# A change to a kernel

A Trainium2 kernel in Tile. Each change is traced through the code before it is run; then its result is given, and at the end why.

## The kernel

This version passes the check below. Parts that the changes do not touch are left out, as marked.

~~~python
from collections import defaultdict
from contextlib import ExitStack
from functools import partial
from types import SimpleNamespace
import concourse.bass as bass
import concourse.tile as tile
from concourse import mybir
from concourse._compat import with_exitstack
F32 = mybir.dt.float32
AF = mybir.ActivationFunctionType
ALU = mybir.AluOpType
AX = mybir.AxisListType
PSUM = bass.MemoryType.PSUM
DRAM = bass.MemoryType.DRAM
P = 128
T = 512
DG = 32
# ... lines 18 to 23 stand in the diff
    nc = tc.nc
    x = a["x"]
    B, C, H, W = x.shape
    L = H * W
    NCH = L // T
    DI = a["mlp_w1T"].shape[1]
    NH = DI // P
    NS = (a["x_wT"].shape[1] - a["dt_wT"].shape[0]) // 2
    NG = NS // SQ
    ND = P // DG
    R = a["dt_wT"].shape[0]
    NX = R + 2 * NS
    KC = a["conv_wT"].shape[0]
    HALO = KC - 1
    WF = W // 2 + 1
# ... lines 39 to 44 stand in the diff
        eng = (nc.sync, nc.scalar)[loads[0] % 2]
        loads[0] += 1
        eng.dma_start(out=t, in_=src)
        return t
    def col(name):
        n = a[name].shape[0] // P
        return const(name, [P, n], a[name].rearrange("(j p) -> p j", p=P))
    w1 = const("w1", [P, DI], a["mlp_w1T"])
    b1 = col("mlp_b1")
    w2 = const("w2", [P, NH, C], a["mlp_w2T"].rearrange("(j p) c -> p j c", p=P))
    b2 = col("mlp_b2")
    win = const("win", [P, 2 * DI], a["in_wT"])
    cb = col("conv_b")
    wx = const("wx", [P, NH, NX], a["x_wT"].rearrange("(j p) r -> p j r", p=P))
    wdt = const("wdt", [R, DI], a["dt_wT"])
    bdt = col("dt_b")
    alog = const("alog", [P, NH * NG * ND], a["alog_q"])
    sel = const("sel", [P, DG], a["c_sel"])
    dvec = col("D")
    wo = const("wo", [P, NH, C], a["out_wT"].rearrange("(j p) c -> p j c", p=P))
    gnw = col("gn_w")
    gnb = col("gn_b")
    ident = const("ident", [P, P], a["c_ident"])
    g0 = const("g0", [P, P], a["c_g0"])
    g1 = const("g1", [P, P], a["c_g1"])
    gam = col("gn_gamma")
    bet = col("gn_beta")
    wagg = const("wagg", [P, 2, C], a["agg_wT"].rearrange("(j p) o -> p j o", p=P))
    bagg = col("agg_b")
    wwg = const("wwg", [P, NF], a["wg_wT"])
    bwg = const("bwg", [P, NF], a["wg_b"].partition_broadcast(P))
    resw = const("resw", [P, 1], a["residual_weight"].partition_broadcast(P))
    eps = cpool.tile([P, 1], F32, tag="eps", name="eps")
    nc.vector.memset(eps, EPS)
    ones = cpool.tile([P, P], F32, tag="ones", name="ones")
    nc.vector.memset(ones, 1.0)
    amat = cpool.tile([P, NH * NG * ND], F32, tag="amat", name="amat")
    nc.scalar.activation(amat, alog, AF.Exp)
    nc.vector.tensor_scalar_mul(amat, amat, -1.0)
    diag = cpool.tile([P, NH, P], F32, tag="diag", name="diag")
    for j in range(NH):
        nc.vector.tensor_scalar_mul(diag[:, j, :], ident, dvec[:, j : j + 1])
    wck = cpool.tile([P, KC, DI], F32, tag="wck", name="wck")
    with tc.tile_pool(name="taps", bufs=1) as taps:
        cwb = taps.tile([P, KC, DI], F32, tag="cwb", name="cwb")
        nc.sync.dma_start(out=cwb, in_=a["conv_wT"].partition_broadcast(P))
        for t in range(KC):
            nc.vector.tensor_mul(wck[:, t, :], win[:, 0:DI], cwb[:, t, :])
    weff0 = cpool.tile([P, C], F32, tag="weff0", name="weff0")
    nc.vector.tensor_scalar_mul(weff0, wagg[:, 0, :], gam[:, 0:1])
    nc.vector.scalar_tensor_tensor(weff0, wagg[:, 1, :], gam[:, 1:2], weff0, ALU.mult, ALU.add)
    bias0 = cpool.tile([P, 1], F32, tag="bias0", name="bias0")
    wts = [cpool.tile([P, NF], F32, tag=f"wts{b}", name=f"wts{b}") for b in range(B)]
# ... lines 98 to 103 stand in the diff
def block0(tc, s):
    nc, B, NCH, NH, NS, NG, ND, R, NX, KC, HALO, C, L, NF, DI = (
        s.nc, s.B, s.NCH, s.NH, s.NS, s.NG, s.ND, s.R, s.NX, s.KC, s.HALO, s.C, s.L, s.NF, s.DI,
    )
    NT = T // P
    with ExitStack() as ctx:
        def pool(name, bufs, **kw):
            return ctx.enter_context(tc.tile_pool(name=name, bufs=bufs, **kw))
        p1 = pool("p1", 1)
        p2 = pool("p2", 2)
# ... lines 114 to 133 stand in the diff
            b, i = divmod(k, NCH)
            d = st[k] = {}
            ps = {}
            def load():
                xt = d["xt"] = p1.tile([P, T], F32, tag="xt", name=f"xt_{k}")
                nc.sync.dma_start(out=xt, in_=s.xflat[b, :, i * T : (i + 1) * T])
            def h1_mm():
                for j in range(NH):
                    ps["h", j] = psum(f"h1_{k}_{j}")
                    nc.tensor.matmul(ps["h", j], s.w1[:, j * P : (j + 1) * P], d["xt"], start=True, stop=True)
            def h1_act():
                d["h1"] = p1.tile([P, NH, T], F32, tag="hd", name=f"h1_{k}")
                for j in range(NH):
                    nc.scalar.activation(d["h1"][:, j, :], ps["h", j], AF.Relu, bias=s.b1[:, j : j + 1])
            def xm_mm():
                ps["xm"] = psum(f"xm_{k}")
                for j in range(NH):
                    nc.tensor.matmul(ps["xm"], s.w2[:, j, :], d["h1"][:, j, :], start=j == 0, stop=j == NH - 1)
            def xm_act():
                xm = d["xm"] = p2.tile([P, HALO + T], F32, tag="xm", name=f"xm_{k}")
                if i == 0:
                    nc.vector.memset(xm[:, 0:HALO], 0.0)
                else:
                    nc.scalar.copy(xm[:, 0:HALO], st[k - 1]["xm"][:, T : T + HALO])
                nc.scalar.activation(xm[:, HALO:], ps["xm"], AF.Identity, bias=s.b2)
            def z_mm():
                for j in range(NH):
                    ps["z", j] = psum(f"z_{k}_{j}")
                    w = s.win[:, DI + j * P : DI + (j + 1) * P]
                    nc.tensor.matmul(ps["z", j], w, d["xm"][:, HALO:], start=True, stop=True)
            def z_act():
                d["zs"] = p2.tile([P, NH, T], F32, tag="zs", name=f"zs_{k}", bufs=3)
                for j in range(NH):
                    nc.scalar.copy(d["zs"][:, j, :], ps["z", j])
            def cv_mm(j):
                ps["cv", j] = psum(f"cv_{k}_{j}")
                for t in range(KC):
                    w = s.wck[:, t, j * P : (j + 1) * P]
                    nc.tensor.matmul(ps["cv", j], w, d["xm"][:, t : t + T], start=t == 0, stop=t == KC - 1)
            def silu_act():
                u = d["u"] = p2.tile([P, NH, T], F32, tag="u", name=f"u_{k}")
                for j in range(NH):
# ... lines 176 to 182 stand in the diff
                    )
            def xd_act():
                xd = d["xd"] = p2.tile([NX, T], F32, tag="xd", name=f"xd_{k}")
                nc.scalar.copy(xd, ps["xd"][0:NX, :])
                bc = d["bc"] = dbc.tile([2, NS, T], F32, tag="bc", name=f"bc_{k}")
                nc.sync.dma_start(out=bc.rearrange("q s t -> (q s) t"), in_=xd[R:NX, :])
            def bc_load():
                for q, tag in enumerate("BC"):
                    t = d[tag] = p2.tile([P, NG - 1 + q, T], F32, tag=f"r{tag}", name=f"r{tag}_{k}")
                    for g in range(1 - q, NG):
                        rows = d["bc"][q, g * SQ : (g + 1) * SQ, :]
                        nc.sync.dma_start(out=t[:, g - 1 + q, :], in_=rows.partition_broadcast(DG))
            def dt_mm():
                for j in range(NH):
                    ps["dt", j] = psum(f"dt_{k}_{j}")
                    nc.tensor.matmul(
                        ps["dt", j], s.wdt[:, j * P : (j + 1) * P], d["xd"][0:R, :], start=True, stop=True
                    )
            def dt_act():
                delta = d["delta"] = p1.tile([P, NH, T], F32, tag="hd", name=f"delta_{k}")
                d["dd"] = dbc.tile([2, DI, T], F32, tag="dd", name=f"dd_{k}")
                for j in range(NH):
                    nc.scalar.activation(delta[:, j, :], ps["dt", j], AF.Softplus, bias=s.bdt[:, j : j + 1])
                for j in range(NH):
                    nc.sync.dma_start(out=d["dd"][0, j * P : (j + 1) * P, :], in_=delta[:, j, :])
            def xd_turn():
                ps["xt"] = turned(f"xdt_{k}")
                for t in range(NT):
                    nc.tensor.transpose(ps["xt"][:, t, 0:NX], d["xd"][:, t * P : (t + 1) * P], s.ident[0:NX, 0:NX])
            def xd_turn_act():
                d["xdt"] = p1.tile([P, NT, NX], F32, tag="xdt", name=f"xdt_{k}")
                nc.scalar.copy(d["xdt"], ps["xt"][:, :, 0:NX])
            def du_turn(h):
                ps["dut"] = turned(f"dut_{k}_{h}")
                for t in range(2):
                    for j in range(NH):
                        at = (2 * h + t) * P
                        nc.tensor.transpose(
                            ps["dut"][:, 2 * t + j, :], d["du"][:, j, at : at + P], s.ident
                        )
            def bt_act(h, n0, n1):
                if h == n0 == 0:
                    d["bt"] = p2.tile([P, NT, NH * ND, DG, SQ], F32, tag="bt", name=f"bt_{k}")
                for n in range(n0, n1):
                    t, q = divmod(n, SQ)
                    src = ps["dut"][:, 2 * t : 2 * t + 2, :].rearrange("p j (g d) -> p (j g) d", d=DG)
                    nc.scalar.activation(
                        d["bt"][:, 2 * h + t, :, :, q], src, AF.Copy, scale=d["xdt"][:, 2 * h + t, R + q : R + q + 1]
                    )
            def du_pool(j):
# ... lines 233 to 235 left out
                nc.gpsimd.tensor_tensor(du, d["delta"][:, j, :], d["u"][:, j, :], ALU.mult)
                nc.sync.dma_start(out=d["dd"][1, j * P : (j + 1) * P, :], in_=du)
            def rep_load(j):
                for q, tag in enumerate(("delta", "du")):
                    t = d[tag, j] = p2.tile([P, ND, T], F32, tag=f"r{tag}", name=f"r{tag}_{k}_{j}")
# ... lines 241 to 243 left out
            return [
                (-9, "pe", load), (-7, "pe", h1_mm), (-6, "act", h1_act), (-5, "pe", xm_mm), (-4, "act", xm_act),
                (-3, "pe", z_mm), (-1, "act", z_act), (0, "pe", partial(cv_mm, 0)), (1, "pe", partial(cv_mm, 1)),
                (2, "act", silu_act), (3, "pe", xd_mm), (4, "act", xd_act), (5, "pe", dt_mm), (5, "pe", xd_turn),
                (5, "act", bc_load), (6, "act", dt_act), (7, "act", xd_turn_act), (7, "pool", partial(du_pool, 0)),
                (7, "pool", partial(du_pool, 1)), (8, "pe", partial(du_turn, 0)), (9, "act", partial(rep_load, 0)),
                (8, "pool", partial(bt_act, 0, 0, 1)), (9, "act", partial(bt_act, 0, 1, 5)),
                (10, "act", partial(bt_act, 0, 5, 8)), (11, "pe", partial(du_turn, 1)),
                (11, "pool", partial(bt_act, 1, 0, 1)), (12, "act", partial(bt_act, 1, 1, 2)),
                (13, "act", partial(bt_act, 1, 2, 5)), (14, "act", partial(bt_act, 1, 5, 8)),
                (16, "pe", partial(rep_load, 1)),
            ]
        def turned(n):
            return pst.tile([P, NT, P], F32, tag="pt", name=f"pt_{n}")
        def norming(k):
            return k >= NCH and 2 <= k % NCH < 2 + NCH // 2
        def place(r, p):
            return (p - r) % ND
        def dbu(u):
# ... lines 263 to 265 left out
            hb = d["hb", j, r] = hpool.tile([P, ND, T], F32, tag="hb", name=f"hb_{k}_{j}_{r}")
            p = 1
            while p < NG:
                m = place(r, p)
                n = min(NG - p, ND - m)
                nc.gpsimd.tensor_tensor(
                    hb[:, p : p + n, :], d["du", j][:, m : m + n, :], d["B"][:, p - 1 : p - 1 + n, :], ALU.mult
                )
                p += n
        def pair(n):
            k, r = divmod(n, NP)
# ... lines 277 to 279 left out
        def dbu_turn(n):
            k, j, r, p = pair(n)
            d = st[k]
            if p == 0:
                b = d["b0"] = psd.tile([P, T], F32, tag="b0", name=f"b0_{k}_{j}_{r}")
# ... lines 285 to 287 left out
        def exps(n):
            k, j, r, p = pair(n)
            d = st[k]
            if p:
                da = psd.tile([P, 2, T], F32, tag="da", name=f"da_{k}_{j}_{r}_{p}")
                d["da", p] = [da[:, 0, :], da[:, 1, :]]
                d["h", j, r] = da
            else:
                d["da", p] = [
                    p2.tile([P, T], F32, tag="da", name=f"da0_{k}_{j}_{r}"),
                    psd.tile([P, T], F32, tag="da1", name=f"da1_{k}_{j}_{r}"),
                ]
            for q in range(2):
                m = place(r, p + q)
                c = (j * NG + p + q) * ND + m
                nc.scalar.activation(d["da", p][q], d["delta", j][:, m, :], AF.Exp, scale=s.amat[:, c : c + 1])
        def scans(n):
# ... lines 305 to 307 left out
            das = d.pop(("da", p))
            ps = d.pop(("h", j, r)) if p else None
            dve = p > 0 and not ((k % 2 or norming(k)) and j == 1 and r == 2)
            last = d["last", j, r, p] = tiny.tile([P, 2], F32, tag=f"st{j}_{r}_{p}", name=f"st_{k}_{j}_{r}_{p}")
            h = ps if dve else p2.tile([P, 2, T], F32, tag="h", name=f"h_{k}_{j}_{r}_{p}")
            for q in range(2):
                b = hb[:, q, :] if p + q else d.pop("b0")
                init = 0.0 if k % NCH == 0 else st[k - 1]["last", j, r, p][:, q : q + 1]
                nc.vector.tensor_tensor_scan(h[:, q, :], das[q], b, init, ALU.mult, ALU.add)
            eng = nc.vector if dve else nc.gpsimd
            eng.tensor_tensor(hb, h, d["C"][:, p : p + 2, :], ALU.mult)
            nc.scalar.copy(last, h[:, :, T - 1])
        def sums(u):
            k, r = divmod(u, NH * NG)
            j, r = divmod(r, NG)
            d = st[k]
            if r == 0:
                y = d["y", j] = psy.tile([P, T], F32, tag="y", name=f"y_{k}_{j}")
                nc.tensor.matmul(y, s.diag[:, j, :], d["u"][:, j, :], start=True, stop=False)
            y = d["y", j]
            for p in range(ND):
                m = place(r, p)
                nc.tensor.matmul(
                    y[m * DG : (m + 1) * DG, :], s.sel, d["hb", j, r][:, p, :], start=False, stop=r == NG - 1
                )
        def post(k):
            b, i = divmod(k, NCH)
            d = st[k]
            def gate(j):
                nc.vector.tensor_mul(d["zs"][:, j, :], d["zs"][:, j, :], d["y", j])
            def o_mm():
                d["po"] = psum(f"o_{k}")
                for j in range(NH):
# ... lines 341 to 348 stand in the diff
            def o_stats():
                nc.vector.bn_stats(stats[b][:, i, :], d["o"])
                st.pop(k - 1, None)
            return [
# ... lines 353 to 479 stand in the diff
            todo[n - 1, "turn"].append(partial(dbu_turn, n))
            todo[n, "scans"].append(partial(scans, n))
            if n % 2 == 0:
                todo[n - 2, "dbu"].append(partial(dbu, n // 2))
            else:
                todo[n + 2, "sums"].append(partial(sums, n // 2))
        slots = [n for n, _ in todo]
        with tc.manual_schedule():
            for n in range(min(slots), max(slots) + 1):
# ... lines 489 to 601 stand in the diff
    p0 = {k[len("L0_conv_"):]: x for k, x in v.items() if k.startswith("L0_conv_")}
    p1 = {k[len("L1_conv_"):]: x for k, x in v.items() if k.startswith("L1_conv_")}
    _, C, H, W = v["x"].shape
    out = {
        "x": v["x"],
        "mlp_w1T": p0["mlp_w1"].T,
        "mlp_w2T": p0["mlp_w2"].T,
        "in_wT": p0["in_proj_w"].T,
        "conv_wT": p0["conv_w"][:, 0, :].T,
        "alog_q": p0["A_log"].reshape(2, 4, 32, 4, 4).transpose(2, 4, 0, 3, 1).reshape(128, 32),
        "x_wT": p0["x_proj_w"].T,
        "dt_wT": p0["dt_proj_w"].T,
        "dt_b": p0["dt_proj_b"],
        "out_wT": p0["out_proj_w"].T,
        "agg_wT": p1["agg_w"].T,
        "wg_wT": p1["wg_w"].T,
        "residual_weight": p1["residual_weight"].reshape(1),
    }
    for k in ("mlp_b1", "mlp_b2", "conv_b", "D", "gn_w", "gn_b"):
        out[k] = p0[k]
    for k in ("gn_gamma", "gn_beta", "agg_b", "wg_b", "filt_w"):
        out[k] = p1[k]
    def groups(n):
        g = np.arange(C) // (C // n)
        return (g[:, None] == g[None, :]) * (n / C)
    def angle(n, rows, cols):
# ... lines 628 to 644 stand in the diff
    return {k: np.ascontiguousarray(x) for k, x in out.items()}
def kernel(**inputs):
    import numpy as _np
    import concourse.bacc as _bacc
    from concourse.bass_utils import run_bass_kernel_spmd as _run
    nc = _bacc.Bacc("TRN2", target_bir_lowering=False, num_devices=1)
    arrays, args = {}, {}
    for name, v in _layout(inputs).items():
        arrays[f"in_{name}"] = v
        args[name] = nc.dram_tensor(f"in_{name}", v.shape, mybir.dt.from_np(v.dtype), kind="ExternalInput").ap()
    shape = arrays["in_x"].shape
    out = nc.dram_tensor("out_0", shape, F32, kind="ExternalOutput").ap()
    with tile.TileContext(nc) as tc:
# ... lines 658 to 660 left out
~~~

## The check

Each version is built for the chip and then run in the instruction-level simulator with its race detector on. The run must end, and the outputs must be finite and agree with the reference within bounds. A version can fail by a data race, a semaphore race, a deadlock, NaN or inf, wrong values, a read of memory that it has not written, or a refusal by the build. The simulator fills memory that was never written with NaN and refuses most reads of bytes that still belong to an earlier tile. Tile gives a tile its slot at its first write; tiles of one tag take their slots in the order in which the code first writes them, while other ready work may be reordered; a deadlock over slots is found when the kernel is built.

## Change 1, to the kernel above

~~~diff
--- before.py
+++ after.py
@@ -18,6 +18,7 @@
 SQ = 4
 NP = 16
 CC = 8
+KEEP = 4
 EPS = 1e-5
 @with_exitstack
 def kernel_body(ctx: ExitStack, tc: tile.TileContext, a: dict, out: bass.AP):
@@ -39,6 +40,8 @@
     NF = a["wg_wT"].shape[1]
     cpool = ctx.enter_context(tc.tile_pool(name="const", bufs=1))
     dpool = ctx.enter_context(tc.tile_pool(name="dram", bufs=1, space=DRAM))
+    spool = ctx.enter_context(tc.tile_pool(name="stats", bufs=2))
+    opool = ctx.enter_context(tc.tile_pool(name="outs", bufs=2, space=DRAM))
     loads = [0]
     def const(name, shape, src):
         t = cpool.tile(shape, F32, tag=name, name=name)
@@ -98,6 +101,7 @@
     x1 = [dpool.tile([C, H, W], F32, tag=f"x1_{b}", name=f"x1_{b}") for b in range(B)]
     x1flat = [t.rearrange("c h w -> c (h w)") for t in x1]
     xflat = x.rearrange("b c h w -> b c (h w)")
+    stats, outs = {}, {}
     shared = SimpleNamespace(**{k: v for k, v in locals().items() if k not in ("ctx", "tc")})
     block0(tc, shared)
     block1(tc, shared)
@@ -114,20 +118,20 @@
         hpool = pool("hb", 4)
         tiny = pool("tiny", 2)
         dbc = pool("dbc", 2, space=DRAM)
-        dob = pool("dob", 2, space=DRAM)
         psp = pool("psp", 2, space=PSUM)
         psy = pool("psy", 1, space=PSUM)
         pst = pool("pst", 1, space=PSUM)
         psd = pool("psd", 1, space=PSUM)
         def psum(n):
             return psp.tile([P, T], F32, tag="pp", name=f"pp_{n}")
+        def turn_bank(n):
+            return pst.tile([P, T], F32, tag="pt", name=f"pt_{n}")
         pb0 = psum("bias0")
         for j in range(2):
             nc.tensor.matmul(pb0[:, 0:1], s.wagg[:, j, :], s.bet[:, j : j + 1], start=j == 0, stop=j == 1)
         nc.vector.tensor_add(s.bias0, pb0[:, 0:1], s.bagg)
         st = {}
-        stats = {}
-        outs = {}
+        stats, outs = s.stats, s.outs
         def replicated(ap):
             return ap.rearrange("d (o t) -> d o t", o=1).to_broadcast([DG, SQ, T])
         def pre(k):
@@ -176,7 +180,7 @@
                     nc.scalar.activation(u[:, j, :], ps["cv", j], AF.Silu, bias=s.cb[:, j : j + 1])
                 nc.scalar.activation(d["zs"], d["zs"], AF.Silu)
             def xd_mm():
-                ps["xd"] = pst.tile([P, T], F32, tag="pt", name=f"pt_xd_{k}")
+                ps["xd"] = turn_bank(f"xd_{k}")
                 for j in range(NH):
                     nc.tensor.matmul(
                         ps["xd"][0:NX, :], s.wx[:, j, :], d["u"][:, j, :], start=j == 0, stop=j == NH - 1
@@ -341,8 +345,8 @@
                     nc.tensor.matmul(d["po"], s.wo[:, j, :], d["zs"][:, j, :], start=j == 0, stop=j == NH - 1)
             def o_act():
                 if i == 0:
-                    stats[b] = tiny.tile([P, NCH, 6], F32, tag="stats", name=f"stats_{b}")
-                    outs[b] = dob.tile([C, L], F32, tag="ob", name=f"ob_{b}")
+                    stats[b] = s.spool.tile([P, NCH, 6], F32, tag="stats", name=f"stats_{b}")
+                    outs[b] = s.opool.tile([C, L], F32, tag="ob", name=f"ob_{b}")
                 d["o"] = p2.tile([P, T], F32, tag="o", name=f"o_{k}", bufs=3)
                 nc.scalar.copy(d["o"], d["po"])
                 nc.sync.dma_start(out=outs[b][:, i * T : (i + 1) * T], in_=d["o"])
@@ -353,127 +357,23 @@
                 (26, "dve", partial(gate, 0)), (34, "dve", partial(gate, 1)), (36, "pe", o_mm), (37, "act", o_act),
                 (50, "dve", o_stats),
             ]
-        def group_norm(b, mat, which, stat, at, then):
-            g = {}
-            def small(n, m=1):
-                g[n] = tiny.tile([P, m], F32, tag=n, name=f"{n}_{which}_{b}")
-                return g[n]
-            def aggregate():
-                nc.vector.bn_aggr(small("mv", 2), stat().rearrange("p n q -> p (n q)"))
-            def mean_mm():
-                ps = g["ps"] = psum(f"gm_{which}_{b}")
-                nc.tensor.matmul(ps[:, 0:1], mat, g["mv"][:, 0:1], start=True, stop=True)
-            def spread_act():
-                mv = g["mv"]
-                nc.scalar.copy(small("mean"), g["ps"][:, 0:1])
-                q = small("q")
-                nc.scalar.activation(q, mv[:, 0:1], AF.Square, scale=-1.0, bias=g["mean"])
-                nc.scalar.activation(q, q, AF.Identity, bias=mv[:, 1:2])
-            def var_mm():
-                ps = g["ps"] = psum(f"gv_{which}_{b}")
-                nc.tensor.matmul(ps[:, 0:1], mat, g["q"], start=True, stop=True)
-            def root_act():
-                nc.scalar.activation(small("rstd"), g["ps"][:, 0:1], AF.Sqrt, bias=s.eps)
-            def invert():
-                nc.vector.reciprocal(g["rstd"], g["rstd"])
-                then(g["mean"], g["rstd"])
-            return [
-                (at, "dve", aggregate), (at, "end", mean_mm), (at + 1, "act", spread_act), (at + 3, "pe", var_mm),
-                (at + 3, "act", root_act), (at + 3, "dve", invert),
-            ]
-        def finish(b):
-            g = {}
-            def start(mean, rstd):
-                for n in ("scale", "bias"):
-                    g[n] = tiny.tile([P, 1], F32, tag=n, name=f"{n}_{b}")
-                nc.scalar.activation(g["scale"], s.gnw, AF.Identity, scale=rstd)
-                nc.scalar.activation(g["bias"], mean, AF.Identity, scale=g["scale"])
-                nc.scalar.activation(g["bias"], g["bias"], AF.Identity, scale=-1.0, bias=s.gnb)
-                g["stat"] = tiny.tile([P, NCH, 6], F32, tag="stats1", name=f"stats1_{b}")
-            def norm_load(i):
-                xr = g["x", i] = p2.tile([P, T], F32, tag="xr", name=f"xr_{b}_{i}")
-                o = g["o", i] = p2.tile([P, T], F32, tag="o", name=f"of_{b}_{i}", bufs=3)
-                nc.sync.dma_start(out=xr, in_=s.xflat[b, :, i * T : (i + 1) * T])
-                nc.sync.dma_start(out=o, in_=outs[b][:, i * T : (i + 1) * T])
-            def norm_act(i):
-                g["n", i] = psum(f"n_{b}_{i}")
-                nc.scalar.activation(g["n", i], g["o", i], AF.Silu, bias=g["bias"], scale=g["scale"])
-            def norm_dve(i):
-                o = g.pop(("o", i))
-                nc.vector.tensor_add(o, g.pop(("n", i)), g.pop(("x", i)))
-                nc.vector.bn_stats(g["stat"][:, i, :], o)
-                nc.sync.dma_start(out=s.x1flat[b][:, i * T : (i + 1) * T], in_=o)
-            def middle(mean, rstd):
-                g["mean"] = mean
-                g["weff"] = tiny.tile([P, C], F32, tag="weff", name=f"weff_{b}")
-                nc.scalar.activation(g["weff"], s.weff0, AF.Identity, scale=rstd)
-                g["acc"] = tiny.tile([P, NCH], F32, tag="acc", name=f"acc_{b}")
-            def bias_mm():
-                g["ps"] = psum(f"bv_{b}")
-                nc.tensor.matmul(g["ps"][:, 0:1], g["weff"], g["mean"], start=True, stop=True)
-            def bias_act():
-                g["bv"] = tiny.tile([P, 1], F32, tag="bv", name=f"bv_{b}")
-                nc.scalar.activation(g["bv"], g["ps"][:, 0:1], AF.Identity, scale=-1.0, bias=s.bias0)
-            def agg_load(i):
-                x1 = g["x1", i] = p2.tile([P, T], F32, tag="xr", name=f"x1_{b}_{i}")
-                nc.sync.dma_start(out=x1, in_=s.x1flat[b][:, i * T : (i + 1) * T])
-            def agg_mm(i):
-                ps = g["pa", i] = psum(f"agg_{b}_{i}")
-                nc.tensor.matmul(ps, g["weff"], g.pop(("x1", i)), start=True, stop=True)
-            def agg_act(i):
-                ps = g.pop(("pa", i))
-                nc.scalar.activation(ps, ps, AF.Relu, bias=g["bv"], accum_out=g["acc"][:, i : i + 1])
-            def pool_dve():
-                g["pooled"] = tiny.tile([P, 1], F32, tag="pooled", name=f"pooled_{b}")
-                nc.vector.reduce_sum(g["pooled"], g["acc"], axis=AX.X)
-            def pool_act():
-                g["pbc"] = tiny.tile([P, P], F32, tag="pbc", name=f"pbc_{b}")
-                nc.scalar.activation(g["pbc"], s.ones, AF.Identity, scale=g["pooled"])
-            def logits_mm():
-                g["ps"] = psum(f"lg_{b}")
-                nc.tensor.matmul(g["ps"][:, 0:NF], g["pbc"], s.wwg, start=True, stop=True)
-            def logits_dve():
-                lg = g["lg"] = tiny.tile([P, NF], F32, tag="lg", name=f"lg_{b}")
-                mx = g["mx"] = tiny.tile([P, 1], F32, tag="mx", name=f"mx_{b}")
-                nc.vector.scalar_tensor_tensor(lg, g["ps"][:, 0:NF], 1.0 / L, s.bwg, ALU.mult, ALU.add)
-                nc.vector.reduce_max(mx, lg, axis=AX.X)
-            def softmax_act():
-                mx, lg = g["mx"], g["lg"]
-                nc.scalar.mul(mx, mx, -1.0)
-                total = g["total"] = tiny.tile([P, 1], F32, tag="total", name=f"total_{b}")
-                nc.scalar.activation(lg, lg, AF.Exp, bias=mx, accum_out=total)
-            def softmax_dve():
-                nc.vector.reciprocal(g["total"], g["total"])
-            def weights_act():
-                nc.scalar.activation(s.wts[b], g["lg"], AF.Identity, scale=g["total"])
-            todo = group_norm(b, s.g0, 0, lambda: stats[b], NP + 7, start)
-            for i in range(NCH):
-                c = (2 + i // 2) * NP
-                r = i % 2
-                todo += [
-                    (c - 3 + r, "pe", partial(norm_load, i)), (c + 2, "act", partial(norm_act, i)),
-                    (c + 3, "dve", partial(norm_dve, i)),
-                ]
-            c += NP
-            todo += group_norm(b, s.g1, 1, lambda: g["stat"], c - 8, middle)
-            todo += [(c - 4, "pe", bias_mm), (c - 4, "act", bias_act)]
-            for i in range(NCH):
-                todo += [
-                    (c + 4, "dve", partial(agg_load, i)), (c + 7, "pe", partial(agg_mm, i)),
-                    (c + 8, "act", partial(agg_act, i)),
-                ]
-                c += NP * (i % 2)
-            return todo + [
-                (c, "dve", pool_dve), (c + 1, "act", pool_act), (c + 4, "pe", logits_mm), (c + 4, "dve", logits_dve),
-                (c + 5, "act", softmax_act), (c + 6, "dve", softmax_dve), (c + 7, "act", weights_act),
-            ]
         n_chunks = B * NCH
         todo = defaultdict(list)
         for k in range(n_chunks):
             for at, phase, f in pre(k) + post(k):
                 todo[at + (k - 1) * NP, phase].append(f)
-        for b in range(B):
-            for at, phase, f in finish(b):
+        io = SimpleNamespace(big=p2, small=tiny, psum=psum)
+        def norm(i):
+            c = (2 + i // 2) * NP
+            return c - 3 + i % 2, c + 2, c + 3
+        def agg(i):
+            c = (2 + NCH // 2 + i // 2) * NP
+            if True:
+                return c + 4, c + 7, c + 8, None
+            c = i * NP
+            return c + 9, c + 15, c + 15, turn_bank
+        for b in range(B - 1):
+            for at, phase, f in finish(s, io, b, NP + 7, norm, agg):
                 todo[at + (b + 1) * NCH * NP, phase].append(f)
         for n in range(n_chunks * NP):
             todo[n - 1, "exps"].append(partial(exps, n))
@@ -489,113 +389,299 @@
                 for phase in ("turn", "sums", "pe", "exps", "act", "pool", "dbu", "gate", "scans", "dve", "end"):
                     for f in todo[n, phase]:
                         f()
+def group_norm(s, io, b, mat, which, stat, at, then):
+    nc = s.nc
+    g = {}
+    def small(n, m=1):
+        g[n] = io.small.tile([P, m], F32, tag=n, name=f"{n}_{which}_{b}")
+        return g[n]
+    def aggregate():
+        nc.vector.bn_aggr(small("mv", 2), stat().rearrange("p n q -> p (n q)"))
+    def mean_mm():
+        ps = g["ps"] = io.psum(f"gm_{which}_{b}")
+        nc.tensor.matmul(ps[:, 0:1], mat, g["mv"][:, 0:1], start=True, stop=True)
+    def spread_act():
+        mv = g["mv"]
+        nc.scalar.copy(small("mean"), g["ps"][:, 0:1])
+        q = small("q")
+        nc.scalar.activation(q, mv[:, 0:1], AF.Square, scale=-1.0, bias=g["mean"])
+        nc.scalar.activation(q, q, AF.Identity, bias=mv[:, 1:2])
+    def var_mm():
+        ps = g["ps"] = io.psum(f"gv_{which}_{b}")
+        nc.tensor.matmul(ps[:, 0:1], mat, g["q"], start=True, stop=True)
+    def root_act():
+        nc.scalar.activation(small("rstd"), g["ps"][:, 0:1], AF.Sqrt, bias=s.eps)
+    def invert():
+        nc.vector.reciprocal(g["rstd"], g["rstd"])
+        then(g["mean"], g["rstd"])
+    return [
+        (at, "dve", aggregate), (at, "end", mean_mm), (at + 1, "act", spread_act), (at + 3, "pe", var_mm),
+        (at + 3, "act", root_act), (at + 3, "dve", invert),
+    ]
+def finish(s, io, b, first, norm, agg):
+    nc, NCH, C, L, NF = s.nc, s.NCH, s.C, s.L, s.NF
+    stats, outs = s.stats, s.outs
+    g = {}
+    def start(mean, rstd):
+        for n in ("scale", "bias"):
+            g[n] = io.small.tile([P, 1], F32, tag=n, name=f"{n}_{b}")
+        nc.scalar.activation(g["scale"], s.gnw, AF.Identity, scale=rstd)
+        nc.scalar.activation(g["bias"], mean, AF.Identity, scale=g["scale"])
+        nc.scalar.activation(g["bias"], g["bias"], AF.Identity, scale=-1.0, bias=s.gnb)
+        g["stat"] = io.small.tile([P, NCH, 6], F32, tag="stats1", name=f"stats1_{b}")
+    def norm_load(i):
+        xr = g["x", i] = io.big.tile([P, T], F32, tag="xr", name=f"xr_{b}_{i}")
+        o = g["o", i] = io.big.tile([P, T], F32, tag="o", name=f"of_{b}_{i}", bufs=3)
+        nc.sync.dma_start(out=xr, in_=s.xflat[b, :, i * T : (i + 1) * T])
+        nc.sync.dma_start(out=o, in_=outs[b][:, i * T : (i + 1) * T])
+    def norm_act(i):
+        g["n", i] = io.psum(f"n_{b}_{i}")
+        nc.scalar.activation(g["n", i], g["o", i], AF.Silu, bias=g["bias"], scale=g["scale"])
+    def norm_dve(i):
+        o = g.pop(("o", i))
+        nc.vector.tensor_add(o, g.pop(("n", i)), g.pop(("x", i)))
+        nc.vector.bn_stats(g["stat"][:, i, :], o)
+        nc.sync.dma_start(out=s.x1flat[b][:, i * T : (i + 1) * T], in_=o)
+    def middle(mean, rstd):
+        g["mean"] = mean
+        g["weff"] = io.small.tile([P, C], F32, tag="weff", name=f"weff_{b}")
+        nc.scalar.activation(g["weff"], s.weff0, AF.Identity, scale=rstd)
+        g["acc"] = io.small.tile([P, NCH], F32, tag="acc", name=f"acc_{b}")
+    def bias_mm():
+        g["ps"] = io.psum(f"bv_{b}")
+        nc.tensor.matmul(g["ps"][:, 0:1], g["weff"], g["mean"], start=True, stop=True)
+    def bias_act():
+        g["bv"] = io.small.tile([P, 1], F32, tag="bv", name=f"bv_{b}")
+        nc.scalar.activation(g["bv"], g["ps"][:, 0:1], AF.Identity, scale=-1.0, bias=s.bias0)
+    def agg_load(i):
+        x1 = g["x1", i] = io.big.tile([P, T], F32, tag="xr", name=f"x1_{b}_{i}")
+        nc.sync.dma_start(out=x1, in_=s.x1flat[b][:, i * T : (i + 1) * T])
+    def agg_mm(i, home):
+        ps = g["pa", i] = (home or io.psum)(f"agg_{b}_{i}")
+        nc.tensor.matmul(ps, g["weff"], g.pop(("x1", i)), start=True, stop=True)
+    def agg_act(i):
+        ps = g.pop(("pa", i))
+        nc.scalar.activation(ps, ps, AF.Relu, bias=g["bv"], accum_out=g["acc"][:, i : i + 1])
+    def pool_dve():
+        g["pooled"] = io.small.tile([P, 1], F32, tag="pooled", name=f"pooled_{b}")
+        nc.vector.reduce_sum(g["pooled"], g["acc"], axis=AX.X)
+    def pool_act():
+        g["pbc"] = io.small.tile([P, P], F32, tag="pbc", name=f"pbc_{b}")
+        nc.scalar.activation(g["pbc"], s.ones, AF.Identity, scale=g["pooled"])
+    def logits_mm():
+        g["ps"] = io.psum(f"lg_{b}")
+        nc.tensor.matmul(g["ps"][:, 0:NF], g["pbc"], s.wwg, start=True, stop=True)
+    def logits_dve():
+        lg = g["lg"] = io.small.tile([P, NF], F32, tag="lg", name=f"lg_{b}")
+        mx = g["mx"] = io.small.tile([P, 1], F32, tag="mx", name=f"mx_{b}")
+        nc.vector.scalar_tensor_tensor(lg, g["ps"][:, 0:NF], 1.0 / L, s.bwg, ALU.mult, ALU.add)
+        nc.vector.reduce_max(mx, lg, axis=AX.X)
+    def softmax_act():
+        mx, lg = g["mx"], g["lg"]
+        nc.scalar.mul(mx, mx, -1.0)
+        total = g["total"] = io.small.tile([P, 1], F32, tag="total", name=f"total_{b}")
+        nc.scalar.activation(lg, lg, AF.Exp, bias=mx, accum_out=total)
+    def softmax_dve():
+        nc.vector.reciprocal(g["total"], g["total"])
+    def weights_act():
+        nc.scalar.activation(s.wts[b], g["lg"], AF.Identity, scale=g["total"])
+    todo = group_norm(s, io, b, s.g0, 0, lambda: stats[b], first, start)
+    for i in range(NCH):
+        at = norm(i)
+        todo += [
+            (at[0], "pe", partial(norm_load, i)), (at[1], "act", partial(norm_act, i)),
+            (at[2], "dve", partial(norm_dve, i)),
+        ]
+    c = at[2] + 5
+    todo += group_norm(s, io, b, s.g1, 1, lambda: g["stat"], c, middle)
+    todo += [(c + 4, "pe", bias_mm), (c + 4, "act", bias_act)]
+    for i in range(NCH):
+        at = agg(i)
+        todo += [
+            (at[0], "dve", partial(agg_load, i)), (at[1], "pe", partial(agg_mm, i, at[3])),
+            (at[2], "act", partial(agg_act, i)),
+        ]
+    c = at[2] + 1
+    return todo + [
+        (c, "dve", pool_dve), (c + 1, "act", pool_act), (c + 4, "pe", logits_mm), (c + 4, "dve", logits_dve),
+        (c + 5, "act", softmax_act), (c + 6, "dve", softmax_dve), (c + 7, "act", weights_act),
+    ]
 def block1(tc, s):
-    nc, B, C, H, W, WF, NF = s.nc, s.B, s.C, s.H, s.W, s.WF, s.NF
+    nc, B, C, H, W, WF, NF, NCH = s.nc, s.B, s.C, s.H, s.W, s.WF, s.NF, s.NCH
+    HH = H // 2
     filt = s.a["filt_w"].rearrange("f c h w q -> h f c (w q)")
     with ExitStack() as ctx:
         def pool(name, bufs, **kw):
             return ctx.enter_context(tc.tile_pool(name=name, bufs=bufs, **kw))
         p1 = pool("fc", 1)
         p2 = pool("f2", 2)
-        p3 = pool("f3", 3)
         psa = pool("psa", 2, space=PSUM)
         psx = pool("psx", 2, space=PSUM)
-        psz = pool("psz", 2, space=PSUM)
-        pso = pool("pso", 2, space=PSUM)
+        psr = pool("psr", 1, space=PSUM)
+        psz = pool("psz", 1, space=PSUM)
+        pso = pool("pso", 1, space=PSUM)
+        psf = pool("psf", 1, space=PSUM)
         def const(name, shape):
             t = p1.tile(shape, F32, tag=name, name=name)
             nc.sync.dma_start(out=t, in_=s.a[name])
             return t
-        fh = const("c_fh", [H, 2 * H])
+        fh = const("c_fh", [H, 2 * WF])
         fwr = const("c_fwr", [W, 2 * WF])
         fwi = const("c_fwi", [W, 2 * WF])
         ihc = const("c_ihc", [H, H])
         ihs = const("c_ihs", [H, H])
         iw = const("c_iw", [W, W])
-        def load(c0):
-            ft = p2.tile([H, NF, CC, 2 * WF], F32, tag="ft", name=f"ft_{c0}")
+        small = pool("small", 1)
+        io = SimpleNamespace(
+            big=pool("big", 3), small=small, psum=lambda n: psf.tile([P, T], F32, tag="pf", name=f"pf_{n}")
+        )
+        t1 = 8 + NCH + 14
+        todo = defaultdict(list)
+        steps = finish(s, io, B - 1, 0, lambda i: (5 + i, 8 + i, 8 + i), lambda i: (t1 + i - 3, t1 + i, t1 + i, None))
+        for at, phase, f in steps:
+            todo[at, phase].append(f)
+        spare = max(at for at, _ in todo) // 3 + 2
+        groups = list(range(0, C, CC))
+        wait = groups[: -(-spare // (B - 1))]
+        rest = groups[len(wait) :]
+        kept, late = wait[-KEEP + 1 :], wait[: -KEEP + 1]
+        units = [(c0, b) for c0 in wait for b in range(B - 1)] + [(c0, B - 1) for c0 in kept]
+        for n, c0 in enumerate(rest):
+            units += [(c0, b) for b in range(B)]
+            for c1 in late[n * len(late) // len(rest) : (n + 1) * len(late) // len(rest)]:
+                units.append((c1, B - 1))
+        N = len(units)
+        u = [SimpleNamespace() for _ in units]
+        fts = {}
+        def load_filter(c0, n):
+            ft = fts[c0] = p2.tile([H, NF, CC, 2 * WF], F32, tag="ft", name=f"ft_{n}", bufs=KEEP)
             for f in range(NF):
                 nc.sync.dma_start(out=ft[:, f], in_=filt[:, f, c0 : c0 + CC, :])
-            return ft
-        def load_x(c0, b):
-            xt = p3.tile([H, CC, W], F32, tag="xt1", name=f"xt1_{c0}_{b}", bufs=4)
-            nc.sync.dma_start(out=xt, in_=s.x1[b][c0 : c0 + CC].rearrange("c h w -> h c w"))
-            return xt
-        def forward(c0, b, ft, xt):
-            n = f"{c0}_{b}"
-            wb = p2.tile([H, CC, 2 * WF], F32, tag="wb", name=f"wb_{n}")
-            nc.vector.tensor_scalar_mul(wb, ft[:, 0], s.wts[b][0:H, 0:1])
-            for f in range(1, NF):
-                nc.vector.scalar_tensor_tensor(wb, ft[:, f], s.wts[b][0:H, f : f + 1], wb, ALU.mult, ALU.add)
-            xs = p2.tile([H, CC, 2, WF], F32, tag="xs", name=f"xs_{n}")
-            for m in range(0, CC, 2):
-                pa = psa.tile([W, 2, 2 * H], F32, tag="pa", name=f"pa_{n}_{m}")
-                for q in range(2):
-                    nc.tensor.matmul(pa[:, q, :], xt[:, m + q, :], fh, start=True, stop=True)
-                sa = p3.tile([W, 2, 2 * H], F32, tag="sa", name=f"sa_{n}_{m}")
-                nc.scalar.copy(sa, pa)
-                px = psx.tile([H, 2, 2 * WF], F32, tag="px", name=f"px_{n}_{m}")
-                for q in range(2):
-                    nc.tensor.matmul(px[:, q, :], sa[:, q, 0:H], fwr, start=True, stop=False)
-                    nc.tensor.matmul(px[:, q, :], sa[:, q, H:], fwi, start=False, stop=True)
-                nc.scalar.copy(xs[:, m : m + 2].rearrange("h c q k -> h c (q k)"), px)
-            return wb, xs
-        def multiply(c0, b, wb, xs):
-            n = f"{c0}_{b}"
-            def t(tag, k=WF):
-                return p2.tile([H, CC, k], F32, tag=tag, name=f"{tag}_{n}")
-            wv = wb.rearrange("h c (k q) -> h c k q", q=2)
-            wre, wim = wv[:, :, :, 0], wv[:, :, :, 1]
-            sq = p2.tile([H, CC, 2, WF], F32, tag="sq", name=f"sq_{n}")
-            nc.scalar.activation(sq, xs, AF.Square)
-            re, im = t("re"), t("im")
-            nc.gpsimd.tensor_tensor(re, sq[:, :, 0, :], sq[:, :, 1, :], ALU.subtract)
-            nc.vector.scalar_tensor_tensor(im, xs[:, :, 0, :], 2.0, xs[:, :, 1, :], ALU.mult, ALU.mult)
-            rr, ii, ri, ir = t("rr"), t("ii"), t("ri"), t("ir")
-            nc.gpsimd.tensor_tensor(rr, re, wre, ALU.mult)
-            nc.vector.tensor_tensor(ii, im, wim, ALU.mult)
-            nc.gpsimd.tensor_tensor(ri, re, wim, ALU.mult)
-            nc.vector.tensor_tensor(ir, im, wre, ALU.mult)
-            y1, y2 = t("y1", W), t("y2", W)
-            nc.vector.tensor_tensor(y1[:, :, 0:WF], rr, ii, ALU.subtract)
-            nc.gpsimd.tensor_tensor(y1[:, :, WF:], ri[:, :, 1 : WF - 1], ir[:, :, 1 : WF - 1], ALU.add)
-            nc.vector.tensor_tensor(y2[:, :, 0:WF], ri, ir, ALU.add)
-            nc.gpsimd.tensor_tensor(y2[:, :, WF:], ii[:, :, 1 : WF - 1], rr[:, :, 1 : WF - 1], ALU.subtract)
-            return y1, y2
-        def inverse(c0, b, xt, y1, y2):
-            n = f"{c0}_{b}"
-            ot = p2.tile([H, CC, W], F32, tag="ot", name=f"ot_{n}")
-            for m in range(0, CC, 4):
-                pz = psz.tile([W, 4, H], F32, tag="pz", name=f"pz_{n}_{m}")
-                for q in range(4):
-                    nc.tensor.matmul(pz[:, q, :], y1[:, m + q, :], ihc, start=True, stop=False)
-                    nc.tensor.matmul(pz[:, q, :], y2[:, m + q, :], ihs, start=False, stop=True)
-                sz = p3.tile([W, 4, H], F32, tag="sz", name=f"sz_{n}_{m}")
-                nc.scalar.copy(sz, pz)
-                po = pso.tile([H, 4, W], F32, tag="po", name=f"po_{n}_{m}")
-                for q in range(4):
-                    nc.tensor.matmul(po[:, q, :], sz[:, q, :], iw, start=True, stop=True)
-                nc.vector.scalar_tensor_tensor(
-                    ot[:, m : m + 4], xt[:, m : m + 4], s.resw[0:H], po, ALU.mult, ALU.add
+        def load(n):
+            if n >= N:
+                return
+            c0, b = units[n]
+            u[n].xt = p2.tile([H, CC, W], F32, tag="xt1", name=f"xt1_{n}", bufs=5)
+            nc.sync.dma_start(out=u[n].xt, in_=s.x1[b][c0 : c0 + CC].rearrange("c h w -> h c w"))
+        def filters(n):
+            if n >= N:
+                return
+            c0, b = units[n]
+            if c0 not in fts:
+                load_filter(c0, n)
+            if n + 1 == N or units[n + 1][0] != c0:
+                u[n].ft = fts[c0] if b < B - 1 and c0 in kept else fts.pop(c0)
+            else:
+                u[n].ft = fts[c0]
+        def mix_first(n):
+            if n < N:
+                u[n].wb = p2.tile([H, CC, 2 * WF], F32, tag="wb", name=f"wb_{n}")
+                nc.scalar.activation(u[n].wb, u[n].ft[:, 0], AF.Copy, scale=s.wts[units[n][1]][0:H, 0:1])
+        def mix(n):
+            if n < N:
+                wb = u[n].wb
+                for f in range(1, NF):
+                    w = s.wts[units[n][1]][0:H, f : f + 1]
+                    nc.gpsimd.scalar_tensor_tensor(wb, u[n].ft[:, f], w, wb, ALU.mult, ALU.add)
+        blocks = [(0, 3), (3, 3), (6, 2)]
+        def over_h(n, i):
+            m, k = blocks[i]
+            pa = psa.tile([W, 3, 2, WF], F32, tag="pa", name=f"pa_{n}_{i}")
+            for q in range(k):
+                nc.tensor.matmul(
+                    pa[:, q].rearrange("w r k -> w (r k)"), u[n].xt[:, m + q, :], fh, start=True, stop=True
                 )
-            nc.sync.dma_start(out=s.out[b, c0 : c0 + CC].rearrange("c h w -> h c w"), in_=ot)
-        units = [(c0, b) for c0 in range(0, C, CC) for b in range(B)]
-        fts = {0: load(0)}
-        xts = {units[0]: load_x(*units[0])}
-        spectra = {}
-        for n in range(len(units) + 1):
-            if n + 1 < len(units):
-                c0, b = units[n + 1]
-                if c0 not in fts:
-                    fts[c0] = load(c0)
-                xts[c0, b] = load_x(c0, b)
-            if n < len(units):
-                c0, b = units[n]
-                spectra[c0, b] = forward(c0, b, fts[c0], xts[c0, b])
-            if n:
-                u = units[n - 1]
-                y1, y2 = multiply(*u, *spectra.pop(u))
-                inverse(*u, xts.pop(u), y1, y2)
+            sa = u[n].sa = p2.tile([W, 3, 2, H], F32, tag="sa", name=f"sa_{n}_{i}")
+            nc.scalar.copy(sa[:, 0:k, :, 0:HH], pa[:, 0:k, :, 0:HH])
+            nc.vector.tensor_copy(sa[:, 0:k, 0, HH:], pa[:, 0:k, 0, 1:])
+            nc.vector.tensor_scalar_mul(sa[:, 0:k, 1, HH:], pa[:, 0:k, 1, 1:], -1.0)
+        def over_w(n, i):
+            m, k = blocks[i]
+            sa = u[n].sa
+            px = u[n].px = psx.tile([H, 3, 2, WF], F32, tag="px", name=f"px_{n}_{i}")
+            for q in range(k):
+                o = px[:, q].rearrange("h r k -> h (r k)")
+                nc.tensor.matmul(o, sa[:, q, 0, :], fwr, start=True, stop=False)
+                nc.tensor.matmul(o, sa[:, q, 1, :], fwi, start=False, stop=True)
+            sq = u[n].sq = psr.tile([H, 2, 3, WF], F32, tag="sq", name=f"sq_{n}_{i}")
+            xs = u[n].xs = p2.tile([H, 2, 3, WF], F32, tag="xs", name=f"xs_{n}_{i}")
+            nc.scalar.activation(xs[:, 1, 0:k], px[:, 0:k, 1], AF.Copy, scale=2.0)
+            nc.scalar.activation(xs[:, 0, 0:k], px[:, 0:k, 0], AF.Square)
+            nc.scalar.activation(px[:, 0:k, 1], px[:, 0:k, 1], AF.Square)
+            nc.vector.tensor_tensor(sq[:, 1, 0:k], px[:, 0:k, 0], xs[:, 1, 0:k], ALU.mult)
+        def products(n, i):
+            m, k = blocks[i]
+            px, sq, xs = u[n].px, u[n].sq, u[n].xs
+            if i == 0:
+                u[n].p = [p2.tile([H, 2, CC, WF], F32, tag=f"pr{q}", name=f"pr{q}_{n}") for q in range(2)]
+            nc.vector.tensor_tensor(sq[:, 0, 0:k], xs[:, 0, 0:k], px[:, 0:k, 1], ALU.subtract)
+            wv = u[n].wb.rearrange("h c (k q) -> h q c k", q=2)
+            for q in range(2):
+                w = wv[:, q : q + 1, m : m + k, :].to_broadcast([H, 2, k, WF])
+                nc.vector.tensor_tensor(u[n].p[q][:, :, m : m + k, :], sq[:, :, 0:k], w, ALU.mult)
+        def sums(n):
+            y1, y2 = u[n].y = [p2.tile([H, CC, W], F32, tag=f"y{q}", name=f"y{q}_{n}") for q in range(2)]
+            pr, pi = u[n].p
+            nc.gpsimd.tensor_tensor(y1[:, :, 0:WF], pr[:, 0], pi[:, 1], ALU.subtract)
+            nc.gpsimd.tensor_tensor(y2[:, :, 0:WF], pi[:, 0], pr[:, 1], ALU.add)
+        def copies(n):
+            y1, y2 = u[n].y
+            nc.scalar.activation(y2[:, :, WF:], y1[:, :, 1 : WF - 1], AF.Copy, scale=-1.0)
+            nc.scalar.copy(y1[:, :, WF:], y2[:, :, 1 : WF - 1])
+        def back_h(n, i):
+            y1, y2 = u[n].y
+            pz = psz.tile([W, 4, H], F32, tag="pz", name=f"pz_{n}_{i}")
+            for q in range(4):
+                nc.tensor.matmul(pz[:, q, :], y1[:, 4 * i + q, :], ihc, start=True, stop=False)
+                nc.tensor.matmul(pz[:, q, :], y2[:, 4 * i + q, :], ihs, start=False, stop=True)
+            u[n].sz = p2.tile([W, 4, H], F32, tag="sz", name=f"sz_{n}_{i}")
+            nc.scalar.copy(u[n].sz, pz)
+        def back_w(n, i):
+            c0, b = units[n]
+            if i == 0:
+                u[n].ot = p2.tile([H, CC, W], F32, tag="ot", name=f"ot_{n}")
+            po = pso.tile([H, 4, W], F32, tag="po", name=f"po_{n}_{i}")
+            for q in range(4):
+                nc.tensor.matmul(po[:, q, :], u[n].sz[:, q, :], iw, start=True, stop=True)
+            at = slice(4 * i, 4 * i + 4)
+            nc.vector.scalar_tensor_tensor(
+                u[n].ot[:, at], u[n].xt[:, at], s.resw[0:H], po, ALU.mult, ALU.add
+            )
+            if i == 1:
+                nc.sync.dma_start(out=s.out[b, c0 : c0 + CC].rearrange("c h w -> h c w"), in_=u[n].ot)
+        with tc.manual_schedule():
+            load(0)
+            filters(0)
+            mix_first(0)
+            mix(0)
+            for n in range(N + 2):
+                fwd, inv = n < N, 0 <= n - 2
+                load(n + 1)
+                filters(n + 1)
+                mix_first(n + 1)
+                if 0 < n <= N:
+                    sums(n - 1)
+                mix(n + 1)
+                for i in range(3):
+                    if fwd:
+                        over_h(n, i)
+                        if i:
+                            products(n, i - 1)
+                    if inv and i != 1:
+                        back_h(n - 2, i // 2)
+                    if inv and i == 1:
+                        back_w(n - 2, 0)
+                    if fwd:
+                        over_w(n, i)
+                    if i == 1 and 0 < n <= N:
+                        copies(n - 1)
+                    for phase in ("pe", "act", "dve", "end"):
+                        for f in todo[3 * n + i, phase]:
+                            f()
+                if inv:
+                    back_w(n - 2, 1)
+                if fwd:
+                    products(n, 2)
 def _layout(inputs):
     import numpy as np
     v = {k: np.asarray(x) for k, x in inputs.items()}
@@ -628,17 +714,20 @@
         return 2 * np.pi * ((np.asarray(rows)[:, None] * np.asarray(cols)[None, :]) % n) / n
     h, w, k = np.arange(H), np.arange(W), np.arange(W // 2 + 1)
     ah, aw, ai = angle(H, h, h), angle(W, w, k), angle(W, k, w)
+    half = np.concatenate([h[: H // 2 + 1], H + h[: H // 2 + 1]])
+    rows = np.concatenate([h[: H // 2], h[: H // 2 - 1 : -1]])
+    out["filt_w"] = out["filt_w"][:, :, rows]
     twice = np.where((k == 0) | (k == W // 2), 1.0, 2.0)[:, None]
     consts = {
         "c_ident": np.eye(C),
         "c_sel": np.repeat(np.eye(32), 4, axis=0),
         "c_g0": groups(4),
         "c_g1": groups(16),
-        "c_fh": np.concatenate([np.cos(ah), -np.sin(ah)], 1) / np.sqrt(H),
+        "c_fh": np.concatenate([np.cos(ah), -np.sin(ah)], 1)[:, half] / np.sqrt(H),
         "c_fwr": np.concatenate([np.cos(aw), -np.sin(aw)], 1) / np.sqrt(W),
         "c_fwi": np.concatenate([np.sin(aw), np.cos(aw)], 1) / np.sqrt(W),
-        "c_ihc": np.cos(ah) / np.sqrt(H),
-        "c_ihs": -np.sin(ah) / np.sqrt(H),
+        "c_ihc": np.cos(ah)[rows] / np.sqrt(H),
+        "c_ihs": -np.sin(ah)[rows] / np.sqrt(H),
         "c_iw": np.concatenate([twice * np.cos(ai), -2.0 * np.sin(ai[1:-1])], 0) / np.sqrt(W),
     }
     out |= {k: np.asarray(x, np.float32) for k, x in consts.items()}
~~~

### Trace

1. The hunks in order.
 - `KEEP = 4`: the new count for tag `ft`.
 - `spool`, `opool`, `stats, outs`: the stats tiles and the DRAM tiles `ob` move to pools that outlive `block0`; 2 bufs each.
 - `turn_bank`: a helper over the same `pst` tag `pt`; `xd_mm` uses it.
 - `finish` and `group_norm` become module functions with `io.big`, `io.small`, `io.psum`; slot times come from `norm` and `agg`. `block0` runs them for `range(B - 1)` only.
 - `block1`: rewritten with pools psa 2, psx 2, psr, psz, pso, psf; half-spectrum `over_h`; a unit list; the last image's `finish` is interleaved.
 - `_layout`: `c_fh` columns cut to `half`; filter, `c_ihc` and `c_ihs` rows permuted by `rows`.

2. Pools. Does `stats[b]` or `outs[b]` lose its bytes before the last `finish`? Both pools are entered on the kernel's `ctx`. `tiny` keeps its other tags through `io.small`. Closed by `opool = ctx.enter_context(...)`.

3. Layout against `over_h`. With H = W, `half` takes cos rows 0..H/2 and sin rows 0..H/2, which is 2·WF columns, the shape of `fh`. `sa[..., 0, HH:]` copies k = 1..HH, and the sin half is negated, so position HH+j holds row H-1-j. `rows` is `h[: H//2 - 1 : -1]`, that is H-1 down to H/2: the same order. The filter (axis 2) and both inverse matrices use `rows`. This agrees.

4. `over_w` and `products`. `xs[1]` = 2·im is read from `px[1]` before the in-place `Square` on the same engine. `sq[1]` = re·2im and `sq[0]` = re² − im². Each VectorE instruction has one PSUM tensor input, which the Trainium skill's PSUM page allows at most. `pr` = (re·wr, im·wr) and `pi` = (re·wi, im·wi); y1 = `pr0 - pi1`, y2 = `pi0 + pr1`. The mirrored columns, −y1 and y2, match the old `ii - rr` and `ri + ir`. GpSimd touches `p`, `y`, `ft` and `wb` only, all SBUF.

5. `block1` rings. PSUM: 2+2+1+1+1+1 = 8 banks, each tile within 2 KiB for H = 128 (`pz` 4·128·4 = 2048; `pa` 3·2·65·4 = 1560). `xt1` lives from trip n-1 to n+2: four tiles in 5 bufs. `y` of n-2 is read in trip n while n-1 is being written: two. `ft`: three kept filters plus one moving: four. The loads at trip n replace filters whose `mix` ran a trip earlier. These close.

6. Units and the late image. `spare` is max//3 + 2; the first unit of image B-1 sits at index ≥ `spare`, so its `mix_first` runs in trip ≥ max//3 + 1, after slot max. `wts[B-1]` is therefore written first. A side question is coverage: `late` is spread over `rest`. For NCH = 8, max is 45 and `spare` 17. With B = 2 and C = 128 (16 groups) `rest` would be empty and late groups would be lost; with B ≥ 3, `wait` has at most 9 of 16 groups and all are covered. B is not printed. `-(-spare // (B - 1))` is written for several images.

7. `block0` timing of `finish`. Old: the loop left `c` at (2 + NCH)·NP, so `logits_mm` stood at residue 4 of a 16-slot period. New: the taken branch of `agg` (`if True:`) gives the last `at[2]` = (2 + NCH//2 + (NCH-1)//2)·16 + 8 = (NCH+1)·16 + 8. `c = at[2] + 1`, so `pool_dve` is at (NCH+1)·16 + 9, `logits_mm` and `logits_dve` at +13, and `softmax_act` at +14. The group-norm times are unchanged: `at[2] + 5` is the old `c - 8`. So only the tail has moved, seven slots earlier.

8. Does the moved tail meet the two `pp` slots (`psp = pool("psp", 2, ...)`)? `(-3, "pe", z_mm)` lands at residue 13 and allocates two `pp` tiles, z_0 and z_1. They are read by `(-1, "act", z_act)` at residue 15. `logits_mm` allocates a third `pp` tile, also at residue 13, phase "pe".
 Which comes first in that list? `todo` is filled from `pre(k) + post(k)` for all k, and only then from `finish`. So z_mm is first, then logits_mm.
 Does the chunk exist? The tail slot is (b+1)·NCH·16 + (NCH+1)·16 + 13 = (k-1)·16 − 3, giving k = (b+2)·NCH + 3. It exists for b ≤ B−3, for example b = 0 with B = 4, NCH = 8: k = 19 of 32.

9. Following the wait. `logits_mm`'s first write takes the slot of z_0 or z_1, so it waits for a read by `z_act`, on ScalarE at residue 15. On ScalarE, `softmax_act` is emitted at residue 14, ahead of `z_act`. `softmax_act` reads `mx` and `lg`, written by `logits_dve`, which reads `g["ps"]`, written by `logits_mm`. The cycle is logits_mm → z_act (slot) → softmax_act (ScalarE order) → logits_dve → logits_mm. The Trainium skill gives ScalarE as strict FIFO, and the code runs under `tc.manual_schedule()`, so the emitted order is taken as the queue order.
 Could an earlier tile's slot be free instead? Both slots belong to z_0 and z_1 at that point: xm's tile was read at residue 12, and z_mm reused it. No third slot exists.

10. The old place, for comparison: residue 4 had `o_mm` (one tile, read at 5) plus the logits tile, which `logits_dve` reads in the same slot. Two tiles fit two slots. The unused branch would give c = NCH·16 and logits at residue 4 again. So for the logits tile the constant 2 is exceeded only by the new timing.

11. The same question in `block1`: `psf` has one slot, and each `pf` tile is read in its own slot or the next, before the next `pf` write (`norm_act`/`norm_dve` in slot 8+i, agg in one slot, gm/gv two apart). `norm_load(i+3)` takes `xr` before `norm_dve(i)` in code, but it waits only on the sync queue, and `norm_dve(i)` needs only earlier loads. No cycle.

12. Weighing. The arithmetic, banks and lifetimes of the new `block1` hold. The moved softmax tail puts three `pp` tiles into two slots, with ScalarE's order closing a cycle whenever B ≥ 3. This is met when the kernel is built, before any value is computed. Were B 2, the unit list would drop late groups for NCH ≥ 8 and outputs would be missing instead. The forecast is a deadlock over PSUM slots.

Verdict before the run: it deadlocks (chance of passing: 14 in 100).

### Result

The version was refused by the build.

~~~text
ValueError: I-49211: Engine Pool is invalid for TensorScalarPtr instruction. Must be DVE. A scalar_tensor_tensor runs only on the Vector engine (DVE), and the compiler refuses the program. Use nc.vector.scalar_tensor_tensor
  line 747, in kernel: kernel_body(tc, args, out)
  line 107, in kernel_body: block1(tc, shared)
  line 656, in block1: mix(0)
  line 585, in mix: nc.gpsimd.scalar_tensor_tensor(wb, u[n].ft[:, f], w, wb, ALU.mult, ALU.add)
~~~

## Trying a fix

The message refuses a TensorScalarPtr instruction on Pool. It arises at line 585 in `mix`, first reached by `mix(0)` at line 656, both in `block1`. The change moved the filter mixing from `nc.vector` to `nc.gpsimd`, but `scalar_tensor_tensor` runs only on DVE. No other printed call has that slip. The repair issues it on `nc.vector`, as before. Two ordering faults stand behind it. Steps 8 and 9 hold: `logits_mm` at residue 13 meets `z_mm`; `c = at[2] + 8` gives (NCH + 2)·NP, the old place. Step 11 overlooked the sync queue: in slot 8 `norm_load(3)` needs the `o` slot of tile 0, freed only by the store in `norm_dve(0)`, which sync receives after that load. Loading at `6 + i` puts the store first.

~~~diff
--- before.py
+++ after.py
@@ -502,5 +502,5 @@
             (at[2], "act", partial(agg_act, i)),
         ]
-    c = at[2] + 1
+    c = at[2] + 8
     return todo + [
         (c, "dve", pool_dve), (c + 1, "act", pool_act), (c + 4, "pe", logits_mm), (c + 4, "dve", logits_dve),
@@ -538,5 +538,5 @@
         t1 = 8 + NCH + 14
         todo = defaultdict(list)
-        steps = finish(s, io, B - 1, 0, lambda i: (5 + i, 8 + i, 8 + i), lambda i: (t1 + i - 3, t1 + i, t1 + i, None))
+        steps = finish(s, io, B - 1, 0, lambda i: (6 + i, 8 + i, 8 + i), lambda i: (t1 + i - 3, t1 + i, t1 + i, None))
         for at, phase, f in steps:
             todo[at, phase].append(f)
@@ -583,5 +583,5 @@
                 for f in range(1, NF):
                     w = s.wts[units[n][1]][0:H, f : f + 1]
-                    nc.gpsimd.scalar_tensor_tensor(wb, u[n].ft[:, f], w, wb, ALU.mult, ALU.add)
+                    nc.vector.scalar_tensor_tensor(wb, u[n].ft[:, f], w, wb, ALU.mult, ALU.add)
         blocks = [(0, 3), (3, 3), (6, 2)]
         def over_h(n, i):
~~~

The mixing moves to the engine the message names; its operands and its place in the order stay, and `wb` has two slots. The tail regains its old residues in `block0`. In `block1` it ends seven slots later, so `spare` grows by two or three and `wait` may gain a group. If B is small, `rest` could then be empty and late groups lost. Further build refusals in the new `block1` remain possible, since tracing stopped at its first mix. Passing is somewhat more likely than not. Chance of passing: 66 in 100.

The patched version passed the check.

The run confirms that the patched version builds and agrees with the reference; it was not run on a chip. Moving the call to `nc.vector` cures the refusal and gives up mixing on GpSimd. The edits `c = at[2] + 8` and `6 + i` were not tested alone, so neither need is proven; they give up the earlier tail and one slot of load lead. The cycle of steps 8 and 9 needs B ≥ 3, a condition the cause omits. Where `rest` is empty, `units` still loses late groups.

## Why change 1 failed

Which engine may run an instruction is a rule of its own, apart from the memory of its operands, and here it comes from the build's message. Before the change `forward` did the accumulation on `nc.vector`, and GpSimd was given `tensor_tensor` only, which protected these lines. The refusal needs no schedule: shapes, memories and slots play no part in it.

On a chip. The build refuses this version, so no program exists and nothing reaches a chip.

The trace in hindsight. Step 4 stopped short at "GpSimd touches `p`, `y`, `ft` and `wb` only, all SBUF". It tested the memory of the operands and took the opcode as legal on that engine. The list is also incomplete: `mix` reads `s.wts` as well, which is likewise in SBUF. In the printed code every earlier `scalar_tensor_tensor` is on `nc.vector`, while GpSimd does `tensor_tensor`; the new line stood out.

The cycle of steps 8 and 9 was not run: the refusal came while `block1` was being traced. It needs three images or more, and B is not printed. The patched version does not have that timing, since its tail is back at residue 0 and the logits at residue 4, so its pass neither proves nor refutes the cycle.

Step 11 closed too early. It followed `xr`, not `o`, whose slot is freed by a store on the same `nc.sync` queue as the loads. Its "gm/gv two apart" is also miscounted: `mean_mm` stands at `at` and `var_mm` at `at + 3`, which does no harm to the `pf` slot. The cycle that follows is likely but was not run, as the patched version loads one slot later. Step 12's "lifetimes of the new `block1` hold" rests on the same reading.

Step 6 is also too general in "the first unit of image B-1 sits at index ≥ `spare`". In its own case of B = 2, NCH = 8 and 16 groups, that unit has index 16 and `spare` is 17, so `mix_first(16)` in trip 15 would read `wts[B-1]` before `weights_act` in slot 45 of that trip writes it (not run).

To carry over. When a change moves an operation to another engine, check that the engine accepts that instruction as well as its operands' memory; here `scalar_tensor_tensor` went from `nc.vector` to `nc.gpsimd`, and the message allows it on DVE only.
